# Attention phase: softmax-denominator summation moved to paired DMA adds and Pool rounds, with a nine-slot probability ring, a third pair semaphore and a new load and maxima schedule

A Trainium2 kernel in raw Bass, reviewed for correctness before it was run.

## The reference

~~~python
import numpy as np
import jax
import jax.numpy as jnp
def _softmax(x, axis=-1):
    return jax.nn.softmax(x, axis=axis)
def _gelu(x):
    return jax.nn.gelu(x, approximate=True)
def _silu(x):
    return jax.nn.silu(x)
def _sigmoid(x):
    return jax.nn.sigmoid(x)
def _layernorm(x, axis=-1, eps=1e-05):
    m = jnp.mean(x, axis=axis, keepdims=True)
    v = jnp.var(x, axis=axis, keepdims=True)
    return (x - m) / jnp.sqrt(v + eps)
def _scatter_add(tgt, idx, src, axis=0):
    return tgt.at[idx].add(src)
def _segment_sum(src, seg, n):
    return jax.ops.segment_sum(src, seg, n)
kernel_name = 'mk_cond_seq_d2_seqx_r2_2882f8'
def setup_inputs(seed: int=0):
    np.random.seed(seed)
    _w = jnp.asarray
    def _rec_inputs():
        import jax
        import jax.numpy as jnp
        _rk = jax.random.key(seed)
        x = 7.22e-05 + 1 * jax.random.normal(jax.random.fold_in(_rk, 1), (2, 2048, 512), jnp.float32)
        _lenS = 2048 - jax.random.randint(jax.random.fold_in(_rk, 7), (2,), 0, max(1, 2048 // 4) + 1, jnp.int32)
        _lenS2 = 2048 - jax.random.randint(jax.random.fold_in(_rk, 8), (2,), 0, max(1, 2048 // 4) + 1, jnp.int32)
        cond_1024 = 0.0061147 + 1.02565 * jax.random.normal(jax.random.fold_in(_rk, 11), (2, 512), jnp.float32)
        return (x, cond_1024)
    x, cond_1024 = _rec_inputs()
    def _L0_cond_setup():
        import jax, jax.numpy as jnp
        import numpy as np
        B, L, D, NH, MLP = (4, 1024, 512, 16, 2048)
        KD = D // NH
        EPS = 1e-05
        def layer_norm(x, scale=None):
            mu = jnp.mean(x, axis=-1, keepdims=True)
            var = jnp.var(x, axis=-1, keepdims=True)
            y = (x - mu) * jax.lax.rsqrt(var + EPS)
            return y * scale if scale is not None else y
        def rotary_pos_emb(x):
            dim, seq = (x.shape[-1], x.shape[-2])
            inv_freqs = 10000.0 ** (-jnp.arange(0, dim, 2, dtype=jnp.float32) / dim)
            grid = jnp.arange(seq, dtype=jnp.float32)[:, None] * inv_freqs[None, :]
            sin = jnp.repeat(jnp.sin(grid), 2, axis=-1)
            cos = jnp.repeat(jnp.cos(grid), 2, axis=-1)
            x1, x2 = (x[..., ::2], x[..., 1::2])
            xs = jnp.stack([-x2, x1], axis=-1).reshape(x.shape)
            return x * cos + xs * sin
        key = jax.random.key(seed)
        ks = jax.random.split(key, 11)
        def lin(k, fan_in, fan_out):
            return jax.random.normal(k, (fan_in, fan_out), jnp.float32) / np.sqrt(fan_in)
        return {'x': jax.random.normal(ks[0], (B, L, D), jnp.float32), 't_emb': jax.random.normal(ks[1], (B, 1, D), jnp.float32), 'w_scale': lin(ks[2], D, D), 'w_offset': lin(ks[3], D, D), 'wq': lin(ks[4], D, D), 'wk': lin(ks[5], D, D), 'wv': lin(ks[6], D, D), 'wo': lin(ks[7], D, D), 'mlp_ln_scale': jnp.ones((D,), jnp.float32), 'w1': lin(ks[8], D, MLP), 'w2': lin(ks[9], MLP, D)}
    _L0_cond_all = _L0_cond_setup()
    _L0_cond_in = {k: v for k, v in _L0_cond_all.items() if k in ('w_scale', 'w_offset', 'wq', 'wk', 'wv', 'wo', 'mlp_ln_scale', 'w1', 'w2')}
    del _L0_cond_all
    def _L1_cond_setup():
        import jax, jax.numpy as jnp
        import numpy as np
        B, S, D = (4, 2048, 512)
        H, K = (16, 64)
        DV = 512
        FINAL = H * K
        EPS_ATT = 1e-30
        EPS_LN = 1e-06
        key = jax.random.key(seed)
        ks = jax.random.split(key, 12)
        s = 0.02
        return {'inputs': jax.random.normal(ks[0], (B, S, D), jnp.float32), 'vector': jax.random.normal(ks[1], (B, DV), jnp.float32), 'attention_weights': jax.random.normal(ks[2], (D, H), jnp.float32) * s, 'temperature': jnp.ones((1, 1, H), jnp.float32), 'values': jax.random.normal(ks[3], (D, H, K), jnp.float32) * s, 'operator': jax.random.normal(ks[4], (FINAL, DV), jnp.float32) * s, 'ff1': jax.random.normal(ks[5], (DV + D, D), jnp.float32) * s, 'ff1_bias': jnp.zeros((1, 1, D), jnp.float32), 'ff2': jax.random.normal(ks[6], (D, D), jnp.float32) * s, 'ff2_bias': jnp.zeros((1, 1, D), jnp.float32), 'ln_gamma': jnp.ones((D,), jnp.float32), 'ln_beta': jnp.zeros((D,), jnp.float32)}
    _L1_cond_all = _L1_cond_setup()
    _L1_cond_in = {k: v for k, v in _L1_cond_all.items() if k in ('attention_weights', 'temperature', 'values', 'operator', 'ff1', 'ff1_bias', 'ff2', 'ff2_bias', 'ln_gamma', 'ln_beta')}
    del _L1_cond_all
    return {'x': x, 'cond_1024': cond_1024, 'L0_cond_w_scale': _L0_cond_in['w_scale'], 'L0_cond_w_offset': _L0_cond_in['w_offset'], 'L0_cond_wq': _L0_cond_in['wq'], 'L0_cond_wk': _L0_cond_in['wk'], 'L0_cond_wv': _L0_cond_in['wv'], 'L0_cond_wo': _L0_cond_in['wo'], 'L0_cond_mlp_ln_scale': _L0_cond_in['mlp_ln_scale'], 'L0_cond_w1': _L0_cond_in['w1'], 'L0_cond_w2': _L0_cond_in['w2'], 'L1_cond_attention_weights': _L1_cond_in['attention_weights'], 'L1_cond_temperature': _L1_cond_in['temperature'], 'L1_cond_values': _L1_cond_in['values'], 'L1_cond_operator': _L1_cond_in['operator'], 'L1_cond_ff1': _L1_cond_in['ff1'], 'L1_cond_ff1_bias': _L1_cond_in['ff1_bias'], 'L1_cond_ff2': _L1_cond_in['ff2'], 'L1_cond_ff2_bias': _L1_cond_in['ff2_bias'], 'L1_cond_ln_gamma': _L1_cond_in['ln_gamma'], 'L1_cond_ln_beta': _L1_cond_in['ln_beta']}
def reference(x, cond_1024, L0_cond_w_scale, L0_cond_w_offset, L0_cond_wq, L0_cond_wk, L0_cond_wv, L0_cond_wo, L0_cond_mlp_ln_scale, L0_cond_w1, L0_cond_w2, L1_cond_attention_weights, L1_cond_temperature, L1_cond_values, L1_cond_operator, L1_cond_ff1, L1_cond_ff1_bias, L1_cond_ff2, L1_cond_ff2_bias, L1_cond_ln_gamma, L1_cond_ln_beta):
    import jax
    import jax.numpy as jnp
    def _L0_cond_ref(x, t_emb, w_scale, w_offset, wq, wk, wv, wo, mlp_ln_scale, w1, w2):
        import jax, jax.numpy as jnp
        import numpy as np
        B, L, D, NH, MLP = (4, 1024, 512, 16, 2048)
        KD = D // NH
        EPS = 1e-05
        def layer_norm(x, scale=None):
            mu = jnp.mean(x, axis=-1, keepdims=True)
            var = jnp.var(x, axis=-1, keepdims=True)
            y = (x - mu) * jax.lax.rsqrt(var + EPS)
            return y * scale if scale is not None else y
        def rotary_pos_emb(x):
            dim, seq = (x.shape[-1], x.shape[-2])
            inv_freqs = 10000.0 ** (-jnp.arange(0, dim, 2, dtype=jnp.float32) / dim)
            grid = jnp.arange(seq, dtype=jnp.float32)[:, None] * inv_freqs[None, :]
            sin = jnp.repeat(jnp.sin(grid), 2, axis=-1)
            cos = jnp.repeat(jnp.cos(grid), 2, axis=-1)
            x1, x2 = (x[..., ::2], x[..., 1::2])
            xs = jnp.stack([-x2, x1], axis=-1).reshape(x.shape)
            return x * cos + xs * sin
        b, l, d = x.shape
        scale = t_emb @ w_scale
        offset = t_emb @ w_offset
        h = layer_norm(x) * scale + offset
        q = h @ wq / jnp.sqrt(jnp.asarray(d, h.dtype))
        q = q.reshape(b, l, NH, KD).transpose(0, 2, 1, 3)
        k = (h @ wk).reshape(b, l, NH, KD).transpose(0, 2, 1, 3)
        v = (h @ wv).reshape(b, l, NH, KD).transpose(0, 2, 1, 3)
        q = rotary_pos_emb(q)
        k = rotary_pos_emb(k)
        logits = jnp.einsum('bhik,bhjk->bhij', q, k)
        a = jax.nn.softmax(logits, axis=-1)
        y = jnp.einsum('bhij,bhjv->bhiv', a, v)
        y = y.transpose(0, 2, 1, 3).reshape(b, l, d)
        x = x + y @ wo
        h2 = layer_norm(x, mlp_ln_scale)
        h2 = jax.nn.gelu(h2 @ w1) @ w2
        return x + h2
    def _L1_cond_ref(inputs, vector, attention_weights, temperature, values, operator, ff1, ff1_bias, ff2, ff2_bias, ln_gamma, ln_beta):
        import jax, jax.numpy as jnp
        import numpy as np
        B, S, D = (4, 2048, 512)
        H, K = (16, 64)
        DV = 512
        FINAL = H * K
        EPS_ATT = 1e-30
        EPS_LN = 1e-06
        att = inputs @ attention_weights
        att = att - jnp.max(att, axis=1, keepdims=True)
        att = jnp.exp(att * temperature)
        v = jnp.einsum('bsi,ihk->bshk', inputs, values)
        cumv = jnp.cumsum(v, axis=1)
        counts = jnp.arange(1, S + 1, dtype=inputs.dtype)[None, :, None]
        denom = att * counts + EPS_ATT
        attn_out = att[..., None] * cumv / denom[..., None]
        attn_out = attn_out.reshape(attn_out.shape[0], S, FINAL)
        op = attn_out @ operator + vector[:, None, :]
        concat = jnp.concatenate([inputs, op], axis=-1)
        res = jax.nn.relu(concat @ ff1 + ff1_bias)
        res = res @ ff2 + ff2_bias + inputs
        mu = jnp.mean(res, axis=-1, keepdims=True)
        var = jnp.mean(jnp.square(res - mu), axis=-1, keepdims=True)
        xhat = (res - mu) * jax.lax.rsqrt(var + EPS_LN)
        return xhat * ln_gamma + ln_beta
    x = _L0_cond_ref(x, cond_1024[:, None, :], L0_cond_w_scale, L0_cond_w_offset, L0_cond_wq, L0_cond_wk, L0_cond_wv, L0_cond_wo, L0_cond_mlp_ln_scale, L0_cond_w1, L0_cond_w2)
    x = _L1_cond_ref(x, cond_1024, L1_cond_attention_weights, L1_cond_temperature, L1_cond_values, L1_cond_operator, L1_cond_ff1, L1_cond_ff1_bias, L1_cond_ff2, L1_cond_ff2_bias, L1_cond_ln_gamma, L1_cond_ln_beta)
    return x
_drawn_inputs = setup_inputs
def setup_inputs(seed=0):
    import zlib
    import numpy as np
    out = dict(_drawn_inputs(seed))
    spreads = {'L0_cond_mlp_ln_scale': (1.0, 0.2),
     'L1_cond_temperature': (1.0, 0.6),
     'L1_cond_ff1_bias': (0.0, 0.406),
     'L1_cond_ff2_bias': (0.0, 0.1),
     'L1_cond_ln_gamma': (1.0, 0.2),
     'L1_cond_ln_beta': (0.0, 0.1)}
    factors = {'L0_cond_w_scale': 2.72,
     'L0_cond_wq': 4.127,
     'L0_cond_wk': 4.14,
     'L1_cond_attention_weights': 64.0,
     'L1_cond_values': 4.354,
     'L1_cond_operator': 4.489}
    for name, (base, spread) in spreads.items():
        noise = np.random.default_rng([zlib.crc32(name.encode()), seed]).standard_normal(out[name].shape)
        drawn = base * np.exp(spread * noise) if base else spread * noise
        out[name] = jnp.asarray(drawn.astype(out[name].dtype))
    for name, factor in factors.items():
        out[name] = (out[name] * factor).astype(out[name].dtype)
    return out
~~~

## The kernel before

This version passed the check below.

Parts that the change does not touch are left out, as marked.

~~~python
from contextlib import ExitStack
import concourse.bass as bass
import numpy as np
from concourse import mybir
F32 = mybir.dt.float32
F32R = mybir.dt.float32r
ACT = mybir.ActivationFunctionType
ALU = mybir.AluOpType
AX = mybir.AxisListType
P = 128
B, L, D = 2, 2048, 512
DC = D // P
NH, KD = 16, 32
G = P // KD
NG = NH // G
MLP = 2048
MC = MLP // P
TB = 512
NB = L // TB
TT = TB // P
LT = L // P
H2, K2 = 16, 64
HK = H2 * K2
HC = HK // P
S3 = 3 * KD
HD = KD // 2
QK = 2 * NG
EPS1 = 1e-5
EPS2 = 1e-6
EPS_ATT = 1e-30
PR = 8
PE_SUMS = (8, 14)
PAIRS = (0, 3, 6, 9, 12)
POOL_FIRST = 2
POOL_ROUNDS = ((5, 0), (7, 5), (9, 3), (11, 6), (12, 11), (14, 9), (16, 15), (18, 12))
POOL_ADDS = G * len(POOL_ROUNDS)
LAST_SUMS = (8, 11, 12, 13, 14, 15)
LAST_ROUNDS = tuple(x for x in POOL_ROUNDS if x[1] not in LAST_SUMS)
K_AT = (2, 6, 10, 14, 18, 22)
V_AT = (26, 30)
LAST_AT = 5
STEPS = NB * LT
UNITS = NG * B
JOBS = G * TT
AHEAD = JOBS + 3
MAX_FROM = 5
NA = B * NB
STACK = 16 * 2 * 3
def clear(nc, sems):
    sems = list(sems)
    with nc.Block() as block:
        @block.sync
        def _(sp):
            for s in sems[0::4]:
                sp.sem_clear(s)
        @block.scalar
        def _(act):
            for s in sems[1::4]:
                act.sem_clear(s)
        @block.vector
        def _(dve):
            for s in sems[2::4]:
                dve.sem_clear(s)
        @block.gpsimd
        def _(pool):
            for s in sems[3::4]:
                pool.sem_clear(s)
def phase(nc, ctx, names):
    return {n: ctx.enter_context(nc.semaphore(n)) for n in names.split()}
def prepare(nc, c, a, t):
    with ExitStack() as ctx:
        def sb(name, shape, dt=F32):
            return ctx.enter_context(nc.sbuf_tensor(name, shape, dt))
        wh, wl = sb("qkv_hi", [P, DC, 3 * D], F32R), sb("qkv_lo", [P, DC, 3 * D], F32R)
        tab = sb("rotary", [P, 2, L])
        cond, b1 = sb("cond", [P, DC, B]), sb("b1_in", [P, DC])
        x = sb("x_in_sb", [P, 2, TT, D])
        st, mv = sb("x_stats", [P, 2, TT, 6]), sb("x_mv", [P, 2, TT, 2])
        va, sd, rs = sb("x_var", [P, 2, TT]), sb("x_sd", [P, 2, TT]), sb("x_rstd", [P, 2, TT])
        hf = sb("h_full", [P, DC, TB])
        hh, hl = sb("h_hi", [P, 2, DC, TB], F32R), sb("h_lo", [P, 2, DC, TB], F32R)
# ... lines 82 to 85 left out
        ps = ctx.enter_context(nc.psum_tensor("ps_pre", [P, 8, 512], F32))
# ... lines 87 to 104 left out
        for n in range(NA):
            for kind, first, count in (("qk", n * QK, QK), ("v", n * TT, TT)):
                for i in range(count):
                    uses += [(kind, first + i)]
                    if n >= MAX_FROM:
                        uses += [("mx", early)]
                        early += 1
        uses += [("b1", 0)]
        for m in range(early, TT * AHEAD):
            uses += [("mx", m)]
            if m == TT * JOBS + TT - 1:
                uses += [("mt", 0)]
        at_use = {u: i for i, u in enumerate(uses)}
# ... lines 118 to 122 left out
        with nc.Block() as block:
# ... lines 124 to 200 left out
            def _(pe):
# ... lines 202 to 212 left out
                def turn(n, f):
# ... lines 214 to 220 left out
                    mm.then_inc(s["turned"], 1)
                def wait_product(n, i, chunk, first):
                    if n == 0 and i == 0 and chunk is not None:
                        pe.wait_ge(s["w_hi"], 2 * chunk + 2)
                    if n == 0 and i == 1 and chunk is not None:
                        pe.wait_ge(s["w_lo"], 2 * chunk + 2)
                    if first and i == 0:
                        pe.wait_ge(s["hi"], DC * (n + 1))
                    if first and i == 2:
                        pe.wait_ge(s["lo"], DC * (n + 1))
                def project(n, i):
# ... lines 232 to 240 left out
                def values(n, j):
                    number = n * TT + j
                    wait_bank("v", number)
                    for m, (w, h) in enumerate(((wh, hh), (wl, hh), (wh, hl))):
                        wait_product(n, m, 2 if j == 0 else None, False)
                        for f in range(DC):
                            mm = nc.tensor.matmul(bank("v", number), h[:, n % 2, f, j * P:(j + 1) * P],
# ... lines 248 to 267 left out
                def maxima(m):
                    j, key = m // TT, m % TT
                    h, rows = j // TT % G, slice(j % TT * P, (j % TT + 1) * P)
                    if j % TT == 0 and key == 0 and j < JOBS:
                        pe.wait_ge(s[f"head_in{h}"], 16 * 6)
                    if j == JOBS and key == 0:
                        pe.wait_ge(s["q1_in"], 16 * 3)
                    wait_bank("mx", m)
                    q = t["q0"][0:S3, h, rows] if j < JOBS else q1[0:S3, rows]
                    nc.tensor.matmul(bank("mx", m), q, t["k0"][0:S3, h, key * TB:(key + 1) * TB], start=True, stop=True)\
                        .then_inc(s["mm"], 1)
                def turn_maxima():
                    pe.wait_ge(s["neg_max"], 1)
                    wait_bank("mt", 0)
                    nc.tensor.transpose(bank("mt", 0)[0:JOBS, 0:P], t["nm"][:, 0, :], c["ident"][:]).then_inc(s["mm"], 1)
                def product(i, f):
                    if i == 0 and f == 0:
# ... lines 285 to 318 left out
                for r, m in enumerate(range(m, TT * AHEAD)):
                    maxima(m)
                    if m == TT * JOBS + TT - 1:
                        turn_maxima()
                    if r < HC * DC:
                        product(r // DC, r % DC)
            @block.vector
            def _(dve):
# ... lines 327 to 365 left out
                def keep_max(m):
                    j, key = m // TT, m % TT
                    wait_done(dve, "mx", m)
                    if j == JOBS and key == 0:
                        dve.wait_ge(s["neg_max"], 1)
                    nc.vector.tensor_reduce(t["pm"][:, j % JOBS, key:key + 1], bank("mx", m), AX.X, ALU.max)\
                        .then_inc(s["mx_free"], 1)
                    if m == TT * JOBS - 1:
                        dve.wait_ge(s["mx_free"], TT * JOBS)
                        nc.vector.tensor_reduce(t["nm"][:, 0, :], t["pm"][:], AX.X, ALU.max, negate=True)\
                            .then_inc(s["neg_max"], 1)
                stats(0)
# ... lines 378 to 420 left out
                nc.vector.tensor_tensor(c["bias1"][:].rearrange("p (f b) -> p f b", b=B),
                                        bank("b1", 0)[:, 0:DC * B].rearrange("p (f b) -> p f b", b=B), b1b,
                                        ALU.add).then_inc(s["b1_out"], 1)
                for m in range(m, TT * AHEAD):
                    keep_max(m)
                    if m == TT * JOBS + TT - 1:
                        wait_done(dve, "mt", 0)
                        nc.vector.tensor_copy(t["mT"][:, 0, :], bank("mt", 0)[0:JOBS, 0:P]).then_inc(s["mt_out"], 1)
            @block.scalar
            def _(act):
# ... lines 431 to 514 left out
                    nc.gpsimd.tensor_tensor(rot[:, u % 2, :], ra[:, u % 2, :], rb[:, u % 2, :], ALU.add)\
                        .then_inc(s["rot"], 1)
                    if u:
                        rotated_lo(u - 1)
                rotated_lo(NA * QK - 1)
def plan():
    steps = []
    for unit in range(UNITS):
        b = unit % B
        for w in range(STEPS):
            j = w + AHEAD
            job = (b, j) if j < STEPS else (1 - b, j - STEPS) if unit + 1 < UNITS else None
            steps.append({"unit": unit, "b": b, "w": w, "n": w // LT, "k": w % LT, "job": job})
    return steps
def attend(nc, c, a, s, t, ps):
    steps = plan()
    kS = t["k0"], t["k1"]
    def q_rows(n):
        return t["q0"] if n == 0 else t["q"][:, :, (n - 1) * TB:n * TB]
    o_ps, l_ps = ps[:, 0, :], ps[:, 1, :]
    sT = [ps[:, 2 + i, :] for i in range(3)]
    mx = [ps[:, 5 + i, :] for i in range(3)]
    blocks = UNITS * NB
    ends = [at for at, st in enumerate(steps) if st["job"] and st["job"][1] % JOBS == JOBS - 1]
    end = len(steps)
    sums0 = t["v"][0:NH * NB, 0, 0:2 * TT, :].rearrange("p (a j) t -> p a (j t)", a=2)
    def shares(n):
        return (LAST_SUMS, LAST_ROUNDS) if n == blocks - 1 else (PE_SUMS, POOL_ROUNDS)
    def by_pe(w):
        return w % LT in shares(w // LT)[0]
    def added(w, h):
        k = w % LT - (w % LT - 1 in PAIRS)
        r = 0 if k == POOL_FIRST else [x for _, x in POOL_ROUNDS].index(k)
        return w // LT * POOL_ADDS + G * r + h + 1
    def pair_sem(n, k):
        m = n * len(PAIRS) + PAIRS.index(k)
        return s[f"paired{m % 2}"], 16 * (m // 2 + 1)
    def summed(w):
        return w // LT * len(PE_SUMS) + shares(w // LT)[0].index(w % LT) + 1
    def max_sem(e):
        return s[f"max_set{e % 2}"], 16 * G * (e // 2 + 1)
    clear(nc, s.values())
    with nc.Block() as block:
        @block.sync
        def _(sp):
            mx_uses, ended, ending = 0, 0, None
            loaded = {}
            def load_q(gq, b, n, sem=None):
                sem = sem or f"q_in{n}"
                cols = slice(n * TB, (n + 1) * TB)
                for part, hl in enumerate((0, 1, 0)):
                    for half in range(2):
                        src = a["qk"][0, b, hl, gq * P + half * 64:gq * P + half * 64 + 64, cols].rearrange("(h i) t -> i h t", h=G)
                        at = part * KD + half * HD
                        sp.dma_start(q_rows(n)[at:at + HD].bitcast(F32), src).then_inc(s[sem], 16)
                loaded[sem] = loaded.get(sem, 0) + STACK
            def load_k(gk, b, piece):
                part, half = piece // 2, piece % 2
                src = a["qk"][1, b, (0, 0, 1)[part], gk * P + half * 64:gk * P + half * 64 + 64, :].rearrange("(h i) t -> i h t", h=G)
                at = part * KD + half * HD
                sp.dma_start(kS[b][at:at + HD].bitcast(F32), src).then_inc(s["k_in"], 16)
                loaded["k_in"] = loaded.get("k_in", 0) + 16
            def load_v(gv, b, half):
                ks = slice(half * LT // 2, (half + 1) * LT // 2)
                cols = slice(half * LT // 2 * P, (half + 1) * LT // 2 * P)
                sp.dma_start(t["v"][:, b, ks].rearrange("p k n -> p (k n)"), a["v"][b, gv * P:(gv + 1) * P, cols])\
                    .then_inc(s["v_in"], 16)
                loaded["v_in"] = loaded.get("v_in", 0) + 16
            def place(i):
                unit, n = i // NB, i % NB
                return unit // B, slice(unit % B * L + n * TB, unit % B * L + (n + 1) * TB)
            def store_values(i):
                g, cols = place(i)
                sp.wait_ge(s["o_kept"], i + 1)
                sp.dma_start(a["yT"][g * P:(g + 1) * P, cols], t["o"][:]).then_inc(s["y_stored"], 16)
            def store_sums(i):
                g, cols = place(i)
                sp.wait_ge(s["l_kept"], i + 1)
                sp.dma_start(a["lS"][g * G:(g + 1) * G, cols], t["l"][0::KD, :]).then_inc(s["l_stored"], 16)
            load_q(0, 0, 1, "q_first1")
            sp.dma_start(t["v"][:, 0].rearrange("p k n -> p (k n)"), a["v"][0, 0:P, :]).then_inc(s["v_first"], 16)
            load_q(0, 0, 2, "q_first2")
            for at, st in enumerate(steps):
                w, b, unit = st["w"], st["b"], st["unit"]
                base, g, gn = unit * STEPS, unit // B, (unit + 1) // B
                if w == 0:
                    if at:
                        sp.wait_ge(s["score"], G * base)
                    load_q(g, b, NB - 1)
                if unit + 1 < UNITS:
                    if w in K_AT or w in V_AT:
                        sp.wait_ge(s["score"], G * (base + w))
                    if w in K_AT:
                        load_k(gn, 1 - b, K_AT.index(w))
                    if w in V_AT:
                        if base:
                            sp.wait_ge(s["pv"], base)
                        load_v(gn, 1 - b, V_AT.index(w))
                    if w % LT == 1 and w > LT:
                        n = w // LT - 1
                        sp.wait_ge(s["score"], G * (base + LT * (n + 1)))
                        load_q(gn, 1 - b, n)
                if ending is not None:
                    e, n = ending
                    sp.wait_ge(s["mx_free"], mx_uses + (TT + 1 if st["job"] else 1))
# ... lines 620 to 626 left out
                if st["job"]:
                    mx_uses += TT
                    if at in ends:
                        ending = ended, st["job"][1] // JOBS
                        ended += 1
                if at == end - 18:
                    sp.wait_ge(s["l_stored"], 16 * (blocks - 3))
                    sp.wait_ge(s["pv"], (UNITS - 1) * STEPS)
                    sp.dma_start(sums0[:, 0, :], a["lS"][:, 0:L].rearrange("h (c t) -> h c t", t=TB)).then_inc(s["l_in"], 16)
                if at == end - 9:
                    sp.wait_ge(s["recip"], 1)
                    sp.dma_start(a["rl"][:, 0:L].rearrange("h (c t) -> h c t", t=TB), sums0[:, 1, :]).then_inc(s["rl_stored"], 16)
                if at >= LT and at % LT == 3:
                    store_values(at // LT - 1)
                if at >= LT and at % LT == LAST_AT + 3:
                    store_sums(at // LT - 1)
            store_values(blocks - 1)
            store_sums(blocks - 1)
            sp.wait_ge(s["y_stored"], 16 * blocks)
            sp.wait_ge(s["l_stored"], 16 * blocks)
            sp.wait_ge(s["rl_stored"], 16)
            sp.wait_ge(s["v_first"], 16)
            for name, count in loaded.items():
# ... lines 650 to 654 left out
        def _(pe):
            mx_uses = 0
            def score(st, at, h):
                u = at * G + h
                if u >= 3:
                    pe.wait_ge(s["exp"], u - 2)
                b, n, k = st["b"], st["n"], st["k"]
                if at == STEPS and h == 0:
                    pe.wait_ge(s["ones_set"], 1)
                nc.tensor.matmul(sT[u % 3], kS[b][0:S3 + 1, h, k * P:(k + 1) * P],
                                 q_rows(n)[0:S3 + 1, h, :], start=True, stop=True)\
                    .then_inc(s["score"], 1)
            def wait_stacks(st):
                unit = st["unit"]
                b, j = st["job"]
                n = j // JOBS
                if b != st["b"]:
                    if n == 0:
# ... lines 673 to 679 left out
                    pe.wait_ge(s[f"q_first{n}"], STACK)
            def maxima(st, k):
                nonlocal mx_uses
                b, j = st["job"]
                if k == 0 and (j % JOBS == 0 or (st["unit"], j) == (0, AHEAD)):
                    wait_stacks(st)
                if mx_uses >= 3:
                    pe.wait_ge(s["mx_free"], mx_uses - 2)
                n, h, q = j // JOBS, j // TT % G, j % TT
                nc.tensor.matmul(mx[mx_uses % 3], q_rows(n)[0:S3, h, q * P:(q + 1) * P],
                                 kS[b][0:S3, h, k * TB:(k + 1) * TB], start=True, stop=True).then_inc(s["mx_full"], 1)
                mx_uses += 1
            def turn_maxima(e):
                nonlocal mx_uses
                pe.wait_ge(s["neg_max"], e + 1)
                pe.wait_ge(s["mx_free"], mx_uses - 2)
                nc.tensor.transpose(mx[mx_uses % 3][0:JOBS, 0:P], t["nm"][:, e % 2, :], c["ident"][:])\
                    .then_inc(s["mx_full"], 1)
                mx_uses += 1
            def values(w):
                n, k = w // LT, w % LT
                unit = steps[w]["unit"]
                pe.wait_ge(s["exp"], G * (w + 1))
                if k == 0 and n:
                    pe.wait_ge(s["o_kept"], n)
                if w == 0:
                    pe.wait_ge(s["v_first"], 16)
                if unit and w % STEPS == 0:
                    pe.wait_ge(s["v_in"], 32 * unit)
                for h in range(G):
                    rows = slice(h * KD, (h + 1) * KD)
                    mm = nc.tensor.matmul(o_ps[rows, :], t["v"][:, steps[w]["b"], k, rows],
                                          t["p"][:, w % PR, h, :], start=(k == 0), stop=(k == LT - 1))
                mm.then_inc(s["pv"], 1)
            def sums(w):
                n, k = w // LT, w % LT
                if k == PE_SUMS[0] and n:
                    pe.wait_ge(s["l_kept"], n)
                pe.wait_ge(s["exp"], G * (w + 1))
                for h in range(G):
                    mm = nc.tensor.matmul(l_ps[h * KD:(h + 1) * KD, :], c["ones"][:, 0:KD], t["p"][:, w % PR, h, :],
                                          start=(k == PE_SUMS[0]), stop=False)
                mm.then_inc(s["psum"], 1)
            def last_sums(n):
                pe.wait_ge(s["acc_done"], POOL_ADDS * n + G * len(shares(n)[1]))
                for h in range(G):
                    mm = nc.tensor.matmul(l_ps[h * KD:(h + 1) * KD, :], c["ones"][:, 0:KD], t["acc"][:, n % 2, h, :],
                                          start=False, stop=True)
                mm.then_inc(s["sum_done"], 1)
            ended, ending = 0, None
            for at, st in enumerate(steps):
                if st["k"] == 0 and at:
                    sem, value = max_sem(at // LT - 1)
                    pe.wait_ge(sem, value)
                for i in range(G):
                    score(st, at, i)
                    if st["job"]:
                        maxima(st, i)
                if at:
                    values(at - 1)
                    if by_pe(at - 1):
                        sums(at - 1)
                    if at >= LT and at % LT == LAST_AT:
                        last_sums(at // LT - 1)
                if ending is not None:
                    turn_maxima(ending)
                    ending = None
                if at in ends:
                    ending = ended
                    ended += 1
            values(end - 1)
            sums(end - 1)
            last_sums(blocks - 1)
        @block.vector
        def _(dve):
            mx_uses, ended, ending = 0, 0, None
            def maxima(st, k):
                nonlocal mx_uses
                r = st["job"][1] % JOBS
                if r == 0 and k == 0 and ended:
                    dve.wait_ge(s["neg_max"], ended)
                dve.wait_ge(s["mx_full"], mx_uses + 1)
                nc.vector.tensor_reduce(t["pm"][:, r, k:k + 1], mx[mx_uses % 3], AX.X, ALU.max)\
                    .then_inc(s["mx_free"], 1)
                mx_uses += 1
            def end_maxima(e):
                dve.wait_ge(s["mx_free"], mx_uses)
                nc.vector.tensor_reduce(t["nm"][:, e % 2, :], t["pm"][:], AX.X, ALU.max, negate=True)\
                    .then_inc(s["neg_max"], 1)
            def keep_maxima(e):
                nonlocal mx_uses
                dve.wait_ge(s["mx_full"], mx_uses + 1)
                if e >= 2:
                    sem, value = max_sem(e - 2)
                    dve.wait_ge(sem, value)
                nc.vector.tensor_copy(t["mT"][:, e % 2, :], mx[mx_uses % 3][0:JOBS, 0:P]).then_inc(s["mx_free"], 1)
                mx_uses += 1
            for at, st in enumerate(steps):
                for i in range(TT if st["job"] else 0):
                    maxima(st, i)
                if ending is not None:
                    keep_maxima(ending)
                    ending = None
                if at in ends:
                    end_maxima(ended)
                    ending = ended
                    ended += 1
                if at == end - 12:
                    dve.wait_ge(s["l_in"], 16)
                    nc.vector.reciprocal(sums0[:, 1, :], sums0[:, 0, :]).then_inc(s["recip"], 1)
        @block.scalar
        def _(act):
            def exps(at, heads):
                for h in heads:
                    if at >= PR:
                        v = at - PR
                        if not by_pe(v):
                            act.wait_ge(s["acc_done"], added(v, h))
                        elif h == 0:
                            act.wait_ge(s["psum"], summed(v))
                        if h == 0:
                            act.wait_ge(s["pv"], v + 1)
                    act.wait_ge(s["score"], at * G + h + 1)
                    nc.scalar.activation(t["p"][:, at % PR, h, :], sT[(at * G + h) % 3], ACT.Exp)\
                        .then_inc(s["exp"], 1)
            def keep_values(n):
                act.wait_ge(s["pv"], LT * (n + 1))
                if n:
                    act.wait_ge(s["y_stored"], 16 * n)
                nc.scalar.activation(t["o"][:], o_ps, ACT.Copy).then_inc(s["o_kept"], 1)
            def keep_sums(n):
                act.wait_ge(s["sum_done"], n + 1)
                if n:
                    act.wait_ge(s["l_stored"], 16 * n)
                nc.scalar.activation(t["l"][:], l_ps, ACT.Copy).then_inc(s["l_kept"], 1)
            for at, st in enumerate(steps):
                if at >= LT and at % LT == 1:
                    keep_values(at // LT - 1)
                if at >= LT and at % LT == LAST_AT + 1:
                    keep_sums(at // LT - 1)
                exps(at, range(G))
            keep_values(blocks - 1)
            keep_sums(blocks - 1)
        @block.gpsimd
        def _(pool):
            def add_pair(n, k):
                w = n * LT + k
                pool.wait_ge(s["exp"], G * (w + 2))
                pool.wait_ge(s["pv"], w + 1)
                sem, value = pair_sem(n, k)
                nc.gpsimd.dma_start(t["p"][:, w % PR], t["p"][:, (w + 1) % PR], accum_op=ALU.add).then_inc(sem, 16)
            def add_round(n, r):
                k = shares(n)[1][r][1]
                w = n * LT + k
                if k in PAIRS:
                    sem, value = pair_sem(n, k)
                    pool.wait_ge(sem, value)
                for h in range(G):
                    pool.wait_ge(s["exp"], w * G + h + 1)
                    x = t["acc"][:, n % 2, h, :]
                    if r == 0:
                        if n >= 2:
                            pool.wait_ge(s["sum_done"], n - 1)
                        first = t["p"][:, POOL_FIRST % PR, h, :]
                    else:
                        pool.wait_ge(s["acc_done"], n * POOL_ADDS + G * (r - 1) + h + 1)
                        first = x
                    nc.gpsimd.tensor_tensor(x, first, t["p"][:, w % PR, h, :], ALU.add).then_inc(s["acc_done"], 1)
            nc.gpsimd.memset(t["k1"][S3:S3 + 1].bitcast(F32), 1.0).then_inc(s["ones_set"], 1)
            pool.wait_ge(s["ones_set"], 1)
            for at in range(end + LT):
                n, k = at // LT, at % LT
                if at < end and k - 2 in PAIRS and not by_pe(at - 2):
                    add_pair(n, k - 2)
                for r, (offset, _) in enumerate(shares(n)[1] if at < end else ()):
                    if offset == k:
                        add_round(n, r)
                for r, (offset, _) in enumerate(shares(n - 1)[1] if n else ()):
                    if offset == LT + k:
                        add_round(n - 1, r)
            nc.gpsimd.dma_reset()
def attention(nc, c, a, t):
    with ExitStack() as ctx:
        def sb(name, shape, dt=F32):
            return ctx.enter_context(nc.sbuf_tensor(name, shape, dt))
        t = dict(
            t, k1=sb("k_stack", [S3 + 1, G, L], F32R), q=sb("q_stack", [S3 + 1, G, L - TB], F32R),
            v=sb("v_tok", [P, B, LT, P]), p=sb("probs", [P, PR, G, TB]), acc=sb("prob_sums", [P, 2, G, TB]),
            o=sb("o_sb", [P, TB]), l=sb("l_sb", [P, TB]))
        ps = ctx.enter_context(nc.psum_tensor("ps_att", [P, 8, 512], F32))
        names = ("q_in0 q_in1 q_in2 q_in3 q_first1 q_first2 v_first k_in v_in mx_full mx_free neg_max max_set0 max_set1 "
                 "score exp pv psum acc_done paired0 paired1 l_in recip rl_stored sum_done o_kept l_kept y_stored l_stored "
                 "ones_set")
        s = phase(nc, ctx, " ".join("at_" + n for n in names.split()))
        s = {n[3:]: v for n, v in s.items()}
        attend(nc, c, a, s, t, ps)
AT_TURN, AT_LOGITS = (1, 2, 4, 6), (3, 8)
AT_OUT = (5, 7, 9, 11)
AT_RECIP, AT_ROOT = 12, 13
WOUT, WQ = DC, 4
CHUNKS = DC + 2 * MC
def feed_forward(nc, c, a):
    with ExitStack() as ctx:
        def sb(name, shape, dt=F32):
            return ctx.enter_context(nc.sbuf_tensor(name, shape, dt))
        woh, wol = sb("wo_hi", [P, DC, D], F32R), sb("wo_lo", [P, DC, D], F32R)
        w1h, w1l = sb("w1_hi", [P, DC, MLP], F32R), sb("w1_lo", [P, DC, MLP], F32R)
        w2h, w2l = sb("w2_hi", [P, MC, D], F32R), sb("w2_lo", [P, MC, D], F32R)
        awh, awl = sb("aw_hi", [P, DC, H2], F32R), sb("aw_lo", [P, DC, H2], F32R)
        awr, lns = sb("aw_raw", [P, DC, H2]), sb("ln_scale_sb", [P, DC])
        x, z = sb("ff_x", [P, TT, D]), sb("ff_z", [P, TT, D])
        yr, rt = sb("ff_y", [P, DC, P]), sb("ff_rl", [P, DC, P])
        yh, yl = sb("ff_y_hi", [P, DC, P], F32R), sb("ff_y_lo", [P, DC, P], F32R)
        hh, hl = sb("ff_h_hi", [P, DC, TB], F32R), sb("ff_h_lo", [P, DC, TB], F32R)
        gf = sb("ff_g", [P, TB])
        gh, gl = sb("ff_g_hi", [P, 2, TB], F32R), sb("ff_g_lo", [P, 2, TB], F32R)
        zf = sb("ff_zT", [P, DC, P])
        zh, zl = sb("ff_zT_hi", [P, DC, 2 * P], F32R), sb("ff_zT_lo", [P, DC, 2 * P], F32R)
        at_sb, am = sb("ff_att", [H2, TB]), sb("ff_amax", [H2, NA])
        st, mv = sb("ff_stats", [P, TT, 6]), sb("ff_mv", [P, TT, 2])
        va, sd, rs = sb("ff_var", [P, TT]), sb("ff_sd", [P, TT]), sb("ff_rstd", [P, TT])
        ps = ctx.enter_context(nc.psum_tensor("ps_ff", [P, 8, 512], F32))
        s = phase(nc, ctx, "ff_l_in ff_recip ff_rl_stored ff_small_in ff_wq_in0 ff_wq_in1 ff_wq_in2 ff_wq_in3 ff_w_hi ff_w_lo "
                           "ff_aw_hi ff_aw_lo ff_x_in ff_y_first0 ff_y_first1 ff_y_in ff_y_n ff_y_hi ff_y_lo ff_o ff_x1 ff_stats ff_aggr ff_var "
                           "ff_root ff_rstd ff_xn ff_x1_st0 ff_x1_st1 ff_x1_st2 ff_x1_st3 ff_x1_in ff_tb ff_h_hi ff_h_lo "
                           "ff_u ff_g ff_g_hi ff_g_lo ff_gw ff_z ff_z_stored ff_tz ff_zf ff_zf_stored ff_zT_hi ff_zT_lo "
                           "ff_att ff_att_out ff_att_stored ff_amax ff_amax_stored")
        s = {n[3:]: v for n, v in s.items()}
# ... lines 908 to 921 left out
        def chunks_at(n, m):
            if n == -1:
                return [m] if 4 <= m < WOUT + 2 * WQ else []
            first = WOUT + 2 * WQ + 2 * m
            return [i for i in (first, first + 1) if i < CHUNKS] if n == 0 else []
        def up_chunks(m):
            return WOUT + 2 * WQ * (m // WQ) + WQ
        uses = []
        for n in turns:
            for m in range(MC):
                if n >= 1:
                    uses += [("tz", (n - 1) * TT + AT_TURN.index(m))] if m in AT_TURN else []
                    uses += [("lg", (n - 1) * 2 + AT_LOGITS.index(m))] if m in AT_LOGITS else []
                if n + 1 < NA:
                    uses += [("o", (n + 1) * TT + AT_OUT.index(m))] if m in AT_OUT else []
            if n + 1 < NA:
                uses += [("tb", (n + 1) * TT + j) for j in range(TT)]
# ... lines 939 to 944 left out
        with nc.Block() as block:
            @block.sync
            def _(sp):
# ... lines 948 to 961 left out
                def load_y(n, j):
# ... lines 963 to 965 left out
                    if v == NB * TT:
                        sp.wait_ge(s["rl_stored"], 16)
                    sp.dma_start(yr[:], y_v[:, :, cols]).then_inc(s["y_in"], 16)
                    for f in range(DC):
# ... lines 970 to 997 left out
                for i in range(4, 8):
                    load_chunk(i)
                sp.dma_start(sums1, l_v).then_inc(s["l_in"], 16)
                for n in turns:
                    for m in range(MC):
# ... lines 1003 to 1007 left out
                        if n >= 1 and m in AT_TURN:
                            store_zT((n - 1) * TT + AT_TURN.index(m))
                        if n >= 1 and m == AT_LOGITS[1]:
                            sp.wait_ge(s["att_out"], 2 * n)
                            sp.dma_start(a["att"][:, (n - 1) * TB:n * TB], at_sb[:]).then_inc(s["att_stored"], 16)
                        if n + 1 < NA:
                            if n >= 0 and m + 1 in AT_OUT[:-1]:
                                load_y(n + 1, AT_OUT.index(m + 1) + 1)
                            if m in AT_OUT:
                                store_x1(n + 1, AT_OUT.index(m))
                        for i in chunks_at(n, m):
                            if i + 4 < CHUNKS:
                                load_chunk(i + 4)
                        if m == AT_RECIP and n == 0:
                            sp.wait_ge(s["recip"], 1)
                            sp.dma_start(r_v, sums1).then_inc(s["rl_stored"], 16)
                        if m == AT_ROOT and 0 <= n < NA:
                            load_x1(n)
# ... lines 1026 to 1122 left out
            def _(act):
# ... lines 1124 to 1135 left out
                def keep_zT(v):
# ... lines 1137 to 1140 left out
                    else:
                        act.wait_ge(s["rl_stored"], 16)
                    nc.scalar.activation(zf[:], by_features("tz", v), ACT.Copy).then_inc(s["zf"], 1)
                def root(n):
# ... lines 1145 to 1175 left out
            def _(dve):
# ... lines 1177 to 1236 left out
                for n in turns:
                    inside, ahead = 0 <= n < NA, n + 1 < NA
                    for m in range(MC):
# ... lines 1240 to 1255 left out
                        if m == AT_RECIP and n == 0:
                            dve.wait_ge(s["l_in"], 16)
                            nc.vector.reciprocal(sums1, sums1).then_inc(s["recip"], 1)
                        if ahead and m == AT_ROOT:
                            normed(n + 1)
# ... lines 1261 to 1297 left out
def average(nc, c, a):
    with ExitStack() as ctx:
        def sb(name, shape, dt=F32):
            return ctx.enter_context(nc.sbuf_tensor(name, shape, dt))
# ... lines 1302 to 1317 left out
        ps = ctx.enter_context(nc.psum_tensor("ps_avg", [P, 8, 512], F32))
# ... lines 1319 to 1341 left out
        LOW_POOL, PARTS_AT, SUMS_DVE = 3, HC - DC - 1, (0, 1)
# ... lines 1343 to 1355 left out
        with nc.Block() as block:
# ... lines 1357 to 1509 left out
            def _(act):
# ... lines 1511 to 1540 left out
                act.wait_ge(s["scale"], 1)
                nc.scalar.activation(lg, lg, ACT.Exp, bias=nb[:], scale=tmp[:]).then_inc(s["exp"], 1)
                weight_hi(1)
                weight_hi(2)
# ... lines 1545 to 1579 left out
            def _(dve):
# ... lines 1581 to 1651 left out
                weight_lo(FF1)
                dve.wait_ge(s["exp"], 1)
                nc.vector.tensor_tensor(cnt, lg, cnt, ALU.mult).then_inc(s["cnt"], 1)
                dve.wait_ge(s["cnt"], 1)
# ... lines 1656 to 1731 left out
def program(nc, a, stop=9):
    def scratch(name, shape):
        return nc.dram_tensor(name, shape, F32).ap()
# ... lines 1735 to 1739 left out
    with ExitStack() as ctx:
        def sb(name, shape, dt=F32):
            return ctx.enter_context(nc.sbuf_tensor(name, shape, dt))
        c = {"ident": sb("ident", [P, P]), "ones": sb("ones", [P, KD]), "scale": sb("scale_all", [P, DC * B]),
             "offset": sb("offset_all", [P, DC * B]), "bias1": sb("bias1_all", [P, DC * B])}
        with ExitStack() as inner:
            def first(name, shape, dt=F32):
                return inner.enter_context(nc.sbuf_tensor(name, shape, dt))
# ... lines 1748 to 1760 left out
def rotary_table():
    freq = (np.float32(10000.0) ** (-np.arange(0, KD, 2, dtype=np.float32) / np.float32(KD))).astype(np.float32)
    grid = (np.arange(L, dtype=np.float32)[:, None] * freq[None, :]).astype(np.float64).T
    cos, sin = np.tile(np.cos(grid), (2 * G, 1)), np.tile(np.sin(grid), (2 * G, 1))
# ... lines 1765 to 1768 left out
def laid_out(i):
    w = {n: np.asarray(i[n]) for n in i}
    qkv = np.concatenate([by_halves(w["L0_cond_wq"]), by_halves(w["L0_cond_wk"]), w["L0_cond_wv"]], 1)
    return {
# ... lines 1773 to 1779 left out
        "temp": np.ascontiguousarray(np.tile(np.repeat(w["L1_cond_temperature"].reshape(H2), NB), B).reshape(P, 1)),
# ... lines 1781 to 1787 left out
        "counts": np.ascontiguousarray(np.tile(np.arange(1, L + 1, dtype=np.float32).reshape(NB, TB), (B * H2, 1))),
    }
def kernel(**inputs):
# ... lines 1791 to 1794 left out
    for name, v in laid_out(inputs).items():
        arrays[f"in_{name}"] = v
        a[name] = nc.dram_tensor(f"in_{name}", v.shape, mybir.dt.from_np(v.dtype), kind="ExternalInput").ap()
    a["out"] = nc.dram_tensor("out", (B * L, D), F32, kind="ExternalOutput").ap()
# ... lines 1799 to 1802 left out
~~~

## The change

The change takes the row sums of the attention probabilities off the TensorEngine for every block but the last. Fourteen of the sixteen key tiles are combined in pairs by accumulating DMAs. Pool folds the pairs and the two single tiles into `acc`, and one group of ones-matmuls per block finishes the sum. To give Pool and the DMAs time, the ring grows to nine slots, three pair semaphores rotate, and the closing matmuls move to step 10 of the next block. Score maxima run one job further ahead, and the K and V loads are spread to fit.

~~~diff
--- before.py
+++ after.py
@@ -27,23 +27,23 @@
 QK = 2 * NG
 EPS1 = 1e-5
 EPS2 = 1e-6
 EPS_ATT = 1e-30
-PR = 8
-PE_SUMS = (8, 14)
-PAIRS = (0, 3, 6, 9, 12)
-POOL_FIRST = 2
-POOL_ROUNDS = ((5, 0), (7, 5), (9, 3), (11, 6), (12, 11), (14, 9), (16, 15), (18, 12))
+PR = 9
+PE_SUMS = ()
+PAIRS = (0, 2, 5, 7, 9, 11, 14)
+POOL_FIRST = 4
+POOL_ROUNDS = ((5, 0), (7, 2), (10, 5), (12, 7), (14, 9), (16, 11), (18, 13), (20, 14))
 POOL_ADDS = G * len(POOL_ROUNDS)
-LAST_SUMS = (8, 11, 12, 13, 14, 15)
+LAST_SUMS = (11, 12, 13, 14, 15)
 LAST_ROUNDS = tuple(x for x in POOL_ROUNDS if x[1] not in LAST_SUMS)
-K_AT = (2, 6, 10, 14, 18, 22)
-V_AT = (26, 30)
-LAST_AT = 5
+K_AT = (2, 6, 9, 18, 22, 25)
+V_AT = (34, 38)
+LAST_AT = 10
 STEPS = NB * LT
 UNITS = NG * B
 JOBS = G * TT
-AHEAD = JOBS + 3
+AHEAD = JOBS + 4
 MAX_FROM = 5
 NA = B * NB
 STACK = 16 * 2 * 3
 def clear(nc, sems):
@@ -547,9 +547,9 @@
         r = 0 if k == POOL_FIRST else [x for _, x in POOL_ROUNDS].index(k)
         return w // LT * POOL_ADDS + G * r + h + 1
     def pair_sem(n, k):
         m = n * len(PAIRS) + PAIRS.index(k)
-        return s[f"paired{m % 2}"], 16 * (m // 2 + 1)
+        return s[f"paired{m % 3}"], 16 * (m // 3 + 1)
     def summed(w):
         return w // LT * len(PE_SUMS) + shares(w // LT)[0].index(w % LT) + 1
     def max_sem(e):
         return s[f"max_set{e % 2}"], 16 * G * (e // 2 + 1)
@@ -712,20 +712,24 @@
                                           t["p"][:, w % PR, h, :], start=(k == 0), stop=(k == LT - 1))
                 mm.then_inc(s["pv"], 1)
             def sums(w):
                 n, k = w // LT, w % LT
-                if k == PE_SUMS[0] and n:
+                opening = shares(n)[0].index(k) == 0
+                if opening and n:
                     pe.wait_ge(s["l_kept"], n)
                 pe.wait_ge(s["exp"], G * (w + 1))
                 for h in range(G):
                     mm = nc.tensor.matmul(l_ps[h * KD:(h + 1) * KD, :], c["ones"][:, 0:KD], t["p"][:, w % PR, h, :],
-                                          start=(k == PE_SUMS[0]), stop=False)
+                                          start=opening, stop=False)
                 mm.then_inc(s["psum"], 1)
             def last_sums(n):
+                opening = not shares(n)[0]
+                if opening and n:
+                    pe.wait_ge(s["l_kept"], n)
                 pe.wait_ge(s["acc_done"], POOL_ADDS * n + G * len(shares(n)[1]))
                 for h in range(G):
                     mm = nc.tensor.matmul(l_ps[h * KD:(h + 1) * KD, :], c["ones"][:, 0:KD], t["acc"][:, n % 2, h, :],
-                                          start=False, stop=True)
+                                          start=opening, stop=True)
                 mm.then_inc(s["sum_done"], 1)
             ended, ending = 0, None
             for at, st in enumerate(steps):
                 if st["k"] == 0 and at:
@@ -839,19 +843,20 @@
                     x = t["acc"][:, n % 2, h, :]
                     if r == 0:
                         if n >= 2:
                             pool.wait_ge(s["sum_done"], n - 1)
-                        first = t["p"][:, POOL_FIRST % PR, h, :]
+                        pool.wait_ge(s["exp"], (n * LT + POOL_FIRST) * G + h + 1)
+                        first = t["p"][:, (n * LT + POOL_FIRST) % PR, h, :]
                     else:
                         pool.wait_ge(s["acc_done"], n * POOL_ADDS + G * (r - 1) + h + 1)
                         first = x
                     nc.gpsimd.tensor_tensor(x, first, t["p"][:, w % PR, h, :], ALU.add).then_inc(s["acc_done"], 1)
             nc.gpsimd.memset(t["k1"][S3:S3 + 1].bitcast(F32), 1.0).then_inc(s["ones_set"], 1)
             pool.wait_ge(s["ones_set"], 1)
             for at in range(end + LT):
                 n, k = at // LT, at % LT
-                if at < end and k - 2 in PAIRS and not by_pe(at - 2):
-                    add_pair(n, k - 2)
+                if 2 <= at < end and (at - 2) % LT in PAIRS and not by_pe(at - 2):
+                    add_pair((at - 2) // LT, (at - 2) % LT)
                 for r, (offset, _) in enumerate(shares(n)[1] if at < end else ()):
                     if offset == k:
                         add_round(n, r)
                 for r, (offset, _) in enumerate(shares(n - 1)[1] if n else ()):
@@ -867,9 +872,9 @@
             v=sb("v_tok", [P, B, LT, P]), p=sb("probs", [P, PR, G, TB]), acc=sb("prob_sums", [P, 2, G, TB]),
             o=sb("o_sb", [P, TB]), l=sb("l_sb", [P, TB]))
         ps = ctx.enter_context(nc.psum_tensor("ps_att", [P, 8, 512], F32))
         names = ("q_in0 q_in1 q_in2 q_in3 q_first1 q_first2 v_first k_in v_in mx_full mx_free neg_max max_set0 max_set1 "
-                 "score exp pv psum acc_done paired0 paired1 l_in recip rl_stored sum_done o_kept l_kept y_stored l_stored "
+                 "score exp pv psum acc_done paired0 paired1 paired2 l_in recip rl_stored sum_done o_kept l_kept y_stored l_stored "
                  "ones_set")
         s = phase(nc, ctx, " ".join("at_" + n for n in names.split()))
         s = {n[3:]: v for n, v in s.items()}
         attend(nc, c, a, s, t, ps)
~~~

## The check

The check is the build for the chip, then a run in the instruction-level simulator with its race detector on. The run must end, and the outputs must be finite and agree with the reference within bounds. The ways it can end:

A. it passes
B. a data race: two accesses to the same memory (SBUF, PSUM or DRAM) that nothing orders, a PSUM bank conflict among them
C. a semaphore race: a wait that different increments can meet, or an increment or clear that is not ordered with a wait and can change what the wait sees
D. deadlock or hang: instructions wait on each other for ever, whether the build finds the cycle, the simulator stops, or the run times out
E. NaN or inf turns up in an output or on the way
F. wrong values: finite, but they differ from the reference by more than the check allows
G. a read of memory that was never written or still holds another tile's data, or an access out of bounds
H. the build refuses the kernel: no space, an operand or instruction that the hardware rules do not allow, or a check of the builder such as low-precision accumulation
I. the chip stops the program with an error

## The review, before the run

**Coverage of the sum.** Pairs are (0,1), (2,3), (5,6), (7,8), (9,10), (11,12) and (14,15); the singles are 4 (`POOL_FIRST`) and 13. Rounds 0, 2, 5, 7, 9, 11, 13 and 14 plus the opener cover all sixteen tiles once. In the last block PE takes 11 to 15. `LAST_ROUNDS` is the first five rounds, so the indices in `added` still hold. Pair 11 is skipped there by `not by_pe(at - 2)`, and pair 14 by `at < end`.

**Ring reuse, PR = 9.** `exps(at)` overwrites step v = at-9.
- It waits `pv` ≥ v+1 for the value matmuls and `acc_done` ≥ `added(v, h)` for Pool.
- For a pair's second tile, `added` maps to the pair's round. Pool passes `pair_sem` before that round, so the DMA's read is covered.
- The DMA overwrites slot w only after `pv` ≥ w+1 and `exp` ≥ G*(w+2).
- Nine does not divide 16, so a fixed `POOL_FIRST % PR` would be wrong. The code now uses `(n * LT + POOL_FIRST) % PR` and waits for that step's exp.

**Deadlock, in steps relative to the block.** Each exp needs only earlier work:
- exp 9 needs round 0 (Pool trip 5, exp 4).
- exp 11 needs trip 7 (exp 6).
- exp 14 needs trip 10 (exp 8).
- exp 16 needs trip 12 (exp 10).
- exp 18 needs trip 14 (exp 12).
- exp 20 needs trip 16 (exp 15).
- exp 22 needs trip 18 (exp 17).
- exp 23 needs trip 20 (exp 19, `pv` 19).

`last_sums` at step 26 needs trip 20, and `keep_sums` at 27 needs `last_sums`. SP stores the sums at 29. No wait points forward.

**Pair semaphores.** Issue trips are 2, 4, 7, 9, 11, 13, 16; wait trips are 5, 7, 10, 12, 14, 16, 20. DMA m+3 reuses m's semaphore:
- m=3 is issued at 9, after the wait at 5.
- m=4 is issued at 11, after 7.
- m=5 is issued at 13, after 10.
- m=6 is issued at 16, after 12.
- The next block's m=7 is issued at 18 after 14, m=8 at 20 after 16, and m=9 at 23 after 20.

At most three are in flight, all on different semaphores. Two semaphores would have failed; three suffice. P14 is issued in the next block's trip 0, and `(at - 2) // LT` names the right block.

**`acc` and `acc_done`.** There are 32 increments per block but the last. Rounds end at trip 20 and the next block's begin at 21, so the counter never interleaves. Buffer n%2 is reopened after `sum_done` ≥ n-1.

**Bank 1.** `last_sums` now opens the group with `start=opening` after `l_kept` ≥ n. The four heads write different quadrants, so their clears do not touch each other, per the PSUM page of the Trainium skill. In the last block `last_sums(30)` runs at k=10, `keep_sums(30)` at ACT k=11, and `sums(11)` opens at PE step 12 behind `l_kept` ≥ 31. The final `last_sums(31)` correctly uses start=False.

**`psum`.** With empty `PE_SUMS`, ACT would wait on it only for by_pe steps. The largest v is 502 (k=6), so it never does.

**AHEAD = 20.** Jobs end at w = 11, 27, 43 and 59, and the maxima are turned one step later. Scores need them at 16, 32, 48 and 64. The next unit's maxima start at w=44; K's last piece goes out at 25 and q0 at 17. V pieces at 34 and 38 precede the next unit. In preparation the extra job is j=19: head 0, columns 384:512 of `q1`. The remaining 80-36=44 maxima still exceed the 32 products.

**End of phase.** At step 494 SP waits for 29 sum stores; store 29 is already issued at 493, so 0 to 28 are all in the queue.

**Space.** k0, k1, q0, q, v, p, acc, o and l take 204 KiB. The visible constants and maxima buffers add about 2.1 KiB, giving about 211,040 bytes. The SBUF page of the Trainium skill leaves about 208 KiB (212,992). `feed_forward` already takes about 212,670, so this fits.

**Least trust.** `q1`'s allocation and load in `prepare` are hidden. If either is fixed at three query tiles, j=19 reads outside it. The `% TT` indexing suggests a full block.

A 88%, B 3%, C 2%, D 2%, E 0.5%, F 1%, G 1.5%, H 1.5%, I 0.5%.

Forecast: A.

## The result

The version passed the check. It also gave the right result on a Trainium2 chip.

## An earlier try

An earlier version of this change failed with a semaphore race:

~~~text
SemaphoreRace: Pool (I-26680) waits for semaphore $180 at_paired0 >= 64, which can be met by Pool (I-26646) (incremented it to 64) and also by Pool (I-26677) (incremented it to 80): on hardware the wait may pass after either.
~~~

From that version to this one:

~~~diff
--- before.py
+++ after.py
@@ -542,19 +542,19 @@
         return (LAST_SUMS, LAST_ROUNDS) if n == blocks - 1 else (PE_SUMS, POOL_ROUNDS)
     def by_pe(w):
         return w % LT in shares(w // LT)[0]
     def added(w, h):
         k = w % LT - (w % LT - 1 in PAIRS)
         r = 0 if k == POOL_FIRST else [x for _, x in POOL_ROUNDS].index(k)
         return w // LT * POOL_ADDS + G * r + h + 1
     def pair_sem(n, k):
         m = n * len(PAIRS) + PAIRS.index(k)
-        return s[f"paired{m % 2}"], 16 * (m // 2 + 1)
+        return s[f"paired{m % 3}"], 16 * (m // 3 + 1)
     def summed(w):
         return w // LT * len(PE_SUMS) + shares(w // LT)[0].index(w % LT) + 1
     def max_sem(e):
         return s[f"max_set{e % 2}"], 16 * G * (e // 2 + 1)
     clear(nc, s.values())
     with nc.Block() as block:
         @block.sync
         def _(sp):
             mx_uses, ended, ending = 0, 0, None
@@ -867,19 +867,19 @@
     with ExitStack() as ctx:
         def sb(name, shape, dt=F32):
             return ctx.enter_context(nc.sbuf_tensor(name, shape, dt))
         t = dict(
             t, k1=sb("k_stack", [S3 + 1, G, L], F32R), q=sb("q_stack", [S3 + 1, G, L - TB], F32R),
             v=sb("v_tok", [P, B, LT, P]), p=sb("probs", [P, PR, G, TB]), acc=sb("prob_sums", [P, 2, G, TB]),
             o=sb("o_sb", [P, TB]), l=sb("l_sb", [P, TB]))
         ps = ctx.enter_context(nc.psum_tensor("ps_att", [P, 8, 512], F32))
         names = ("q_in0 q_in1 q_in2 q_in3 q_first1 q_first2 v_first k_in v_in mx_full mx_free neg_max max_set0 max_set1 "
-                 "score exp pv psum acc_done paired0 paired1 l_in recip rl_stored sum_done o_kept l_kept y_stored l_stored "
+                 "score exp pv psum acc_done paired0 paired1 paired2 l_in recip rl_stored sum_done o_kept l_kept y_stored l_stored "
                  "ones_set")
         s = phase(nc, ctx, " ".join("at_" + n for n in names.split()))
         s = {n[3:]: v for n, v in s.items()}
         attend(nc, c, a, s, t, ps)
 AT_TURN, AT_LOGITS = (1, 2, 4, 6), (3, 8)
 AT_OUT = (5, 7, 9, 11)
 AT_RECIP, AT_ROOT = 12, 13
 WOUT, WQ = DC, 4
 CHUNKS = DC + 2 * MC
~~~

## Which parts matter

Each of these was run through the same check:

- the change without its part at lines 721 to 727 (from `start=(k == PE_SUMS[0]), stop=False)`) of the kernel before: was refused by the build ("IndexError: tuple index out of range /   line 877, in attention: attend(nc, c, a, s, t, ps) /   line 654, in attend: @block.tensor")
- the change without its part at lines 843 to 843 (from `first = t["p"][:, POOL_FIRST % PR, h, :]`) of the kernel before: failed with a data race ("RaceCondition: Single-core race (core 0) / WRITE(probs) without proper synchronization with prior op READ(probs) which is Pool instruction #141, but this WRITE is only synchronized with Pool instructions through #137. / Prior Instruction I-26570 :  PL TensorTensor wait:S[at_exp]>=1 out=[dt.float32@prob_sums_set:[[4096, 128], [1, 512]]] in=[dt.float32@probs_set+8192:[[18432, 128], [1, 512]], dt.float32@probs_set:[[18432, 128], [1, 512]]] op=AluOpType.add  update:S[at_acc_done]++1")

## Why

**Pair semaphores.** Pool issues each accumulating DMA two trips after the pair's first tile and waits for it in that pair's round. Pair (14,15) of block 0 has m = 6. It is issued in trip 16 and waited for in trip 20, by round `(20, 14)`.

In trip 20, `if 2 <= at < end and (at - 2) % LT in PAIRS` stands before the round loops. It first issues the k = 2 pair of block 1, which has m = 8.

- With `m % 2`, m = 6 and m = 8 shared `paired0`. The wait was 16 * (6 // 2 + 1) = 64, and m = 8 raised the semaphore to 80. The earlier try failed with exactly these numbers: `at_paired0 >= 64`, met by an increment to 64 and by one to 80. The DMA page of the Trainium skill gives the hardware reason: with two DMAs in flight on one semaphore, the later one's increments can fill the earlier one's count.
- With `m % 3`, `paired0` carries m = 0, 3, 6 and 9. The DMA with m = 9 goes out in trip 23, after the wait for m = 6 (now 48) in trip 20. The other reuses keep the same order: 3 is issued in trip 9 after the wait in 5, 4 in 11 after 7, 5 in 13 after 10, 6 in 16 after 12, 7 in 18 after 14, and 8 in 20 after 16.

**The opening operand of `acc`.** Round 0 in trip 5 now reads tile 4. The pair DMAs before it are those for k = 0 and k = 2. The second waits `exp` ≥ G * 4 = 16, which covers steps 0 to 3 only. The new `pool.wait_ge(s["exp"], (n * LT + POOL_FIRST) * G + h + 1)` asks for 17 + h in block 0.

The run without this part reported a race. The prior read waits `S[at_exp]>=1`, so w = 0 and h = 0. Its first input lies at 8192 = 4 * 2048, which is slot 4. The message does not name the write. By the code it is step 4's exp: `at >= PR` is false there, so that exp waits for nothing from Pool. Step 13's exp, which reuses slot 4, waits `acc_done` ≥ 1, the increment of that very read.

The old schedule needed no such wait. `add_pair` for k = 3 ran in trip 5 before round 0 and waited `exp` ≥ 20, which covered tile 2.

**Ring slot.** Nine does not divide 16, so tile 4 of block 1 lies in slot 20 % 9 = 2. The omission run failed in block 0, where both expressions give slot 4, so it does not test the index. The old index with the new wait was not run.

**Opening the sum in PSUM bank 1.** With `PE_SUMS = ()`, the expression `PE_SUMS[0]` has no value, and the run without lines 721 to 727 stopped at that IndexError. The build ended there, so the run says nothing about PSUM. By the code, blocks 0 to 30 have no other matmul that opens the group, so `last_sums` must carry `start=opening`. The PSUM page of the Trainium skill says a matmul without the clearing flag adds where the written bit is set, so `start=False` would have added block n to what earlier blocks left. Not run.

**Counters.** A block's rounds end in trip 20 and the next block's begin in trip 21, so the `acc_done` ranges of 32 do not mix. Buffer `n % 2` reopens behind `sum_done` ≥ n - 1.

**Not settled.** The values of `LAST_AT`, `AHEAD`, `K_AT` and `V_AT`, and the `l_kept` wait in `last_sums`, were not varied singly. The pass shows only that they work together.

## On a chip

The version also gave the right result on a Trainium2 chip, so the simulator pass is not the only evidence. One right run does not show that every timing of the pair DMAs against Pool and ACT is safe; that rests on the semaphore counts in the code and on the race detector's pass.

## The review in hindsight

The forecast was right. The deciding step was the table of issue and wait trips with its conclusion "Two semaphores would have failed; three suffice." The earlier try failed at that place, with m = 8 issued in trip 20 ahead of the wait for m = 6.

One step was right but thin. On the opener, the review says "a fixed `POOL_FIRST % PR` would be wrong" and names the new exp wait only in passing. The omission run failed in block 0, where the fixed index still gives slot 4, so there the missing wait was the fault. Comparing the exp value that Pool already held, 16 after the k = 2 pair, with the 17 that tile 4 needs would have shown why the wait was added.

The doubt about `q1` and the question whether the tensors fit were closed by the pass; the byte count itself was not confirmed.

## What to carry to other kernels

When several DMAs rotate over a few semaphores and each is waited for by its own count, as here, list the issue trip and the wait trip of each, in code order within the trip, and require that the next DMA on a semaphore is issued behind the completion of the previous one, here by the wait for it. Trip numbers show this order where one engine both issues and waits, as Pool does here; across engines look for the semaphore that enforces it. Do this again at the block boundary whenever the schedule moves, since the longest wait may overlap the next block's first issues. When a tile index in a schedule changes, check whether a read relied on a wait that some neighbouring instruction happened to make. When a tuple becomes empty, look for every `[0]` on it.
